# A change to a kernel

A Trainium2 kernel in raw Bass. Each change is traced through the code before it is run; then its result is given, and at the end why.

## The inputs

From the reference program:

~~~python
kernel_name = 'mk_vit_tower_d1_tok_img256_r4_701a72'
~~~

The reference program's inputs, by name, type and shape:

~~~text
x: float32 [2, 1, 1024, 64]
L0_tok_d_gamma_batched: float32 [1024, 1024]
L0_tok_Wq: float32 [64, 64]
L0_tok_bq: float32 [64]
L0_tok_Wk: float32 [64, 64]
L0_tok_bk: float32 [64]
L0_tok_Wv: float32 [64, 64]
L0_tok_bv: float32 [64]
L0_tok_Wo: float32 [64, 64]
L0_tok_bo: float32 [64]
L0_tok_prelu_a: float32 []
L0_attn_E: float32 [64, 256]
L0_attn_Dx: float32 [256, 64]
L0_attn_Dy: float32 [256, 64]
L0_ffn_gate_w: float32 [64, 8]
L0_ffn_gate_b: float32 [8]
L0_ffn_w1: float32 [8, 64, 256]
L0_ffn_b1: float32 [8, 256]
L0_ffn_w2: float32 [8, 256, 64]
L0_ffn_b2: float32 [8, 64]
~~~

## The kernel

This version passes the check below. Parts that the changes do not touch are left out, as marked.

~~~python
import concourse.bass as bass
from concourse import mybir
from contextlib import ExitStack
B, T, D = 2, 1024, 64
N = 256
NE, F = 8, 256
P = 128
NT = T // P
HALF = T // 2
CAP = (5 * B * T) // (4 * NE)
SLOTS = NE * CAP
KS = CAP // 64
PAIRS = NE // 2
DECAY = 0.97
TILE_DECAY = DECAY ** P
WARM = 6
LN_EPS, L1_EPS = 1e-5, 1e-12
BIG = 1e35
PARAMS = [("wo", 2 * D), ("bo", D), ("dxt", N), ("dyt", N), ("et", 2 * D), ("a", 1), ("b1", 2 * NE), ("b2", PAIRS * D), ("gate", 2 * NE), ("gb", NE)]
CONSTS = [("ident", P), ("ident97", P), ("upper", P), ("tri", P), ("near", P), ("prev", P),
          ("grow", 1), ("decay", 1), ("first", NT * NE), ("base", NT * NE), ("halves", 2)]
# ... lines 22 to 47 stand in the diff
    for name, width in table:
        out[name] = (at, at + width)
        at += width
    return out, at
PCOL, PWIDTH = columns(PARAMS)
CCOL, CWIDTH = columns(CONSTS)
def build(nc, xT, wa, gammaT, params, consts, w1, w2, out, slots_in, slots_out):
# ... lines 55 to 59 left out
    with ctx:
        def sb(name, shape, dt=f32):
            return ctx.enter_context(nc.sbuf_tensor(name, shape, dt))
        def pb(name, shape, dt=f32):
            return ctx.enter_context(nc.psum_tensor(name, shape, dt))
        def sem(name):
            return ctx.enter_context(nc.semaphore(name))
        def both(name, shape, dt=f32):
# ... lines 68 to 73 stand in the diff
        par = sb("par", [P, PWIDTH])
        cst = sb("cst", [P, CWIDTH])
        warm = sb("warm", [P, HALF], bf16)
        w1_sb = sb("w1_sb", [D, NE, F])
        w2_sb = sb("w2_sb", [P, NE, 2, D])
        ones = sb("ones", [P, 1])
        ones8 = sb("ones8", [P, NT])
        junk = sb("junk", [P, 1])
        big = sb("big", [P, P])
        zeros = sb("zeros", [P, SLOTS * D // P])
        tri_bf = sb("tri_bf", [P, P], bf16)
# ... lines 85 to 116 stand in the diff
        oh = both("oh", [P, NT, NE], bf16)
        slot_i = both("slot_i", [P, NT], i32)
# ... lines 119 to 147 stand in the diff
            return slice(i * HALF, (i + 1) * HALF)
        def over(col, n):
            return col.unsqueeze(2).to_broadcast([P, NT, n])
        d_x = [sem(f"d_x{b}") for b in range(B)]
# ... lines 152 to 154 left out
        d_xb = [sem(f"d_xb{p}") for p in range(PAIRS)]
# ... lines 156 to 162 left out
        s_ret, s_mix, s_y = sem("s_ret"), sem("s_mix"), sem("s_y")
# ... lines 164 to 166 left out
        s_vn, s_vt, s_vtev = sem("s_vn"), sem("s_vt"), sem("s_vtev")
        s_dx, s_u = sem("s_dx"), sem("s_u")
        s_usum, s_cm, s_m, s_beta = sem("s_usum"), sem("s_cm"), sem("s_m"), sem("s_beta")
# ... lines 170 to 172 left out
        s_wt, s_wtev = sem("s_wt"), sem("s_wtev")
        s_c, s_st = sem("s_c"), sem("s_st")
        s_a, s_aev = sem("s_a"), sem("s_aev")
        s_sa, s_saev = sem("s_sa"), sem("s_saev")
        s_dy, s_yy = sem("s_dy"), sem("s_yy")
        s_q, s_qsq, s_p = sem("s_q"), sem("s_qsq"), sem("s_p")
        s_h2, s_h2sq, s_h3 = sem("s_h2"), sem("s_h2sq"), sem("s_h3")
        s_h3t, s_h3tev = sem("s_h3t"), sem("s_h3tev")
        s_lg, s_lgev, s_dl, s_ex = sem("s_lg"), sem("s_lgev"), sem("s_dl"), sem("s_ex")
        s_oh, s_cum, s_cumev, s_slot = sem("s_oh"), sem("s_cum"), sem("s_cumev"), sem("s_slot")
        s_xt, s_xtev = sem("s_xt"), sem("s_xtev")
# ... lines 184 to 191 left out
        def _(sp):
            sp.dma_start(wa_sb[:, :], wa).then_inc(d_wa, 16)
            sp.dma_start(x_sb[0][:, :], xT[0]).then_inc(d_x[0], 16)
            for i in range(NT):
                sp.dma_start(gam[:, i, :], gammaT[i]).then_inc(d_gam[i], 16)
            sp.dma_start(par[:, :], params).then_inc(d_par, 16)
# ... lines 198 to 203 left out
            sp.wait_ge(d_scatter, 16 * B * NT)
            src = slots_in.rearrange("(g e p k) d -> g e p (k d)", g=2, e=PAIRS, p=64)
            for p in range(PAIRS):
                for g in range(2):
                    sp.dma_start(xb[64 * g:64 * g + 64, p, :, :].rearrange("p k d -> p (k d)"), src[g, p]).then_inc(d_xb[p], 16)
            dst = slots_out.rearrange("(g e p k) d -> g e p (k d)", g=2, e=PAIRS, p=64)
            for p in range(PAIRS):
                sp.wait_ge(s_yb, p + 1)
                for g in range(2):
                    sp.dma_start(dst[g, p], yb_sb[64 * g:64 * g + 64, p, :, :].rearrange("p k d -> p (k d)")).then_inc(d_yb, 16)
            for n, (b, first, tiles) in enumerate(GROUPS):
                sp.wait_ge(s_fin, n + 1)
                for f in range(2):
                    lo, hi = f * HALF + first // 2 * P, f * HALF + (first + tiles) // 2 * P
                    sp.dma_start(out[b, lo:hi, :].rearrange("(j p) d -> p j d", p=P),
                                 fin[b][:, first + f:first + tiles:2, :]).then_inc(d_out, 16)
            sp.wait_ge(d_out, 16 * 2 * len(GROUPS))
        @block.gpsimd
        def _(pool):
            nc.gpsimd.memset(warm[:, :], 0.0).then_inc(s_set, 1)
            nc.gpsimd.memset(zeros[:, :], 0.0).then_inc(s_set, 1)
            nc.gpsimd.memset(ones[:, :], 1.0).then_inc(s_set, 1)
# ... lines 226 to 237 stand in the diff
                pool.wait_ge(s_h3, b + 1)
                for j in range(NT):
# ... lines 240 to 248 stand in the diff
                for j in range(first, first + tiles):
                    nc.gpsimd.indirect_dma_start(
                        yg[b][:, j, :], None, slots_out[:, :],
                        bass.IndirectOffsetOnAxis(ap=slot_i[b][:, j:j + 1], axis=0),
                        bounds_check=SLOTS - 1, oob_is_err=False).then_inc(d_gather[n], 16)
        @block.scalar
        def _(act):
            fn = nc.scalar.activation
            def proj(b, i):
                act.wait_ge(s_proj, 5 * b + i + 1)
                dst = [q_sb[b][:, hs(0)], k_sb[b][:, hs(0)], q_sb[b][:, hs(1)], k_sb[b][:, hs(1)],
                       v_sb[b][:, :, :].rearrange("p j d -> p (j d)")][i]
                fn(dst, S[(21 * b + i) % 3][:, :], ACT.Copy).then_inc(s_projev, 1)
            def retained(b, i):
                act.wait_ge(s_gv, NT * (b + 1))
                fn(ret[b][:, :], R[:, :], ACT.Copy).then_inc(s_ret, 1)
            def half_root(b, k):
                c = col_sb[b]
                act.wait_ge(s_var[k], b + 1)
                fn(c[:, 30 + k, :], c[:, 25 + k, :], ACT.Sqrt, scale=0.25).then_inc(s_root[k], 1)
            def centre(b, i):
                act.wait_ge(s_hc, b + 1)
                fn(sq[b][:, :, :], hc[b][:, :, :], ACT.Square).then_inc(s_hsq, 1)
            def norm(b, k):
# ... lines 273 to 299 stand in the diff
                act.wait_ge(s_h2, b + 1)
                fn(sq[b][:, :, :], h2c[b][:, :, :], ACT.Square).then_inc(s_h2sq, 1)
# ... lines 302 to 308 stand in the diff
                    "chunk": chunk, "aT": aT_, "q": q, "h2": h2, "h3": h3_}
            for stage, b, i in ORDER:
                if stage in mine:
                    mine[stage](b, i)
            for b in range(B):
                act.wait_ge(s_dl, b + 1)
# ... lines 315 to 321 stand in the diff
                        act.wait_ge(s_dn, p - 1)
                    a = PCOL["b1"][0] + 2 * (p + PAIRS * g)
                    fn(hm[:, p % 2, g, 0, :], UPB[2 * g][:, 0:CAP], ACT.Relu, bias=par[:, a:a + 1]).then_inc(s_hma, 1)
        @block.vector
        def _(dve):
            count = [0]
            def link(ins):
                count[0] += 1
                ins.then_inc(s_chain, 1)
                dve.wait_ge(s_chain, count[0])
            tt, tsc, stt = nc.vector.tensor_tensor, nc.vector.tensor_scalar, nc.vector.scalar_tensor_tensor
            reduce = nc.vector.tensor_reduce
            def inverse_root(b, k, dst):
                c = col_sb[b]
# ... lines 336 to 338 left out
                link(tt(t, r0, v, ALU.mult))
                link(stt(t, t, 0.25, half, ALU.mult, ALU.add))
                link(nc.vector.reciprocal(dst, t))
            def score(b, i):
# ... lines 343 to 348 left out
                tt(gs[:, n % NG, :], S[(21 * b + 5 + i) % 3][:, :], gam[:, s, hs(f)], ALU.mult).then_inc(s_gs, 1)
            def retained(b, i):
# ... lines 351 to 354 left out
                nc.vector.tensor_copy(tri_bf[:, :], ccol("tri")).then_inc(s_bfc, 1)
                nc.vector.memset(ones_bf[:, :], 1.0).then_inc(s_bfc, 1)
                et = pcol("et").rearrange("p (c d) -> p c d", c=2)
                link(reduce(et_mean[:, :], et, AX, ALU.add))
                link(tsc(et_mean[:, :], et_mean[:, :], 1.0 / D, None, ALU.mult))
                tt(etc[:, :, :], et, et_mean[:, :].unsqueeze(2).to_broadcast([P, 2, D]), ALU.subtract).then_inc(s_etc, 1)
# ... lines 361 to 367 stand in the diff
            def centre(b, i):
                c = col_sb[b]
                link(reduce(c[:, 0, :], h[b][:, :, :], AX, ALU.add))
                link(tsc(c[:, 1, :], c[:, 0, :], 1.0 / D, None, ALU.mult))
                tt(hc[b][:, :, :], h[b][:, :, :], over(c[:, 1, :], D), ALU.subtract).then_inc(s_hc, 1)
            def norm(b, k):
                c = col_sb[b]
                if k == 0:
                    dve.wait_ge(s_hsq, b + 1)
                    link(reduce(c[:, 2, :], sq[b][:, :, :], AX, ALU.add))
                    tsc(c[:, 25, :], c[:, 2, :], 1.0 / D, LN_EPS, ALU.mult, ALU.add).then_inc(s_var[0], 1)
                    tsc(c[:, 3, :], c[:, 2, :], 1.0 / D, None, ALU.mult)
                    dve.wait_ge(s_var[0], b + 1)
                    inverse_root(b, 0, c[:, 4, :])
                    tt(vn[b][:, :, :], hc[b][:, :, :], over(c[:, 4, :], D), ALU.mult).then_inc(s_vn, 1)
                else:
                    link(tt(c[:, 5, :], c[:, 4, :], c[:, 4, :], ALU.mult))
                    link(tt(c[:, 5, :], c[:, 5, :], c[:, 3, :], ALU.mult))
                    tsc(c[:, 26, :], c[:, 5, :], LN_EPS, None, ALU.add).then_inc(s_var[1], 1)
                    dve.wait_ge(s_var[1], b + 1)
            def usum(b, i):
                c = col_sb[b]
                inverse_root(b, 1, c[:, 6, :])
# ... lines 391 to 402 stand in the diff
                link(tsc(c[:, 10, :], c[:, 10, :], L1_EPS, None, ALU.max))
                nc.vector.reciprocal(c[:, 11, :], c[:, 10, :]).then_inc(s_beta, 1)
                dve.wait_ge(s_beta, b + 1)
                link(stt(c[:, 20, :], c[:, 7, :], ccol("grow"), c[:, 11, :], ALU.mult, ALU.mult))
                tsc(c[:, 21, :], c[:, 20, :], TILE_DECAY, None, ALU.mult).then_inc(s_cl, 1)
                link(tsc(c[:, 12, :], c[:, 11, :], ccol("decay"), None, ALU.mult))
            def scan(b, i):
# ... lines 410 to 442 stand in the diff
                    inverse_root(b, 2, c[:, 15, :])
                    link(tt(c[:, 16, :], c[:, 12, :], c[:, 15, :], ALU.mult))
                    link(tt(c[:, 16, :], c[:, 16, :], c[:, 11, :], ALU.mult))
                    link(tt(c[:, 17, :], c[:, 16, :], c[:, 16, :], ALU.mult))
                    dve.wait_ge(s_qsq, b + 1)
                    link(reduce(c[:, 18, :], sq[b][:, :, :], AX, ALU.add))
                    link(tt(c[:, 18, :], c[:, 18, :], c[:, 17, :], ALU.mult))
                    tsc(c[:, 28, :], c[:, 18, :], 1.0 / D, LN_EPS, ALU.mult, ALU.add).then_inc(s_var[3], 1)
                    dve.wait_ge(s_var[3], b + 1)
# ... lines 452 to 458 stand in the diff
                tt(h2c[b][:, :, :], hc[b][:, :, :], pq[b][:, :, :], ALU.add).then_inc(s_h2, 1)
                dve.wait_ge(s_h2sq, b + 1)
                link(reduce(c[:, 22, :], sq[b][:, :, :], AX, ALU.add))
                tsc(c[:, 29, :], c[:, 22, :], 1.0 / D, LN_EPS, ALU.mult, ALU.add).then_inc(s_var[4], 1)
                dve.wait_ge(s_var[4], b + 1)
            def h3_(b, i):
                c = col_sb[b]
                inverse_root(b, 4, c[:, 23, :])
                tt(h3[b][:, :, :], h2c[b][:, :, :], over(c[:, 23, :], D), ALU.mult).then_inc(s_h3, 1)
            def gates(b, i):
# ... lines 469 to 475 stand in the diff
                dve.wait_ge(s_dl, b + 1)
                first = ccol("first").rearrange("p (j e) -> p j e", e=NE)
                link(stt(key[b][:, :, :], lg[b][:, :, :], 0.0, first, ALU.is_equal, ALU.mult))
                link(reduce(c[:, 37, :], key[b][:, :, :], AX, ALU.max))
                tt(oh[b][:, :, :], key[b][:, :, :], over(c[:, 37, :], NE), ALU.is_equal).then_inc(s_oh, 1)
                dve.wait_ge(s_oh, b + 1)
                base = ccol("base").rearrange("p (j e) -> p j e", e=NE)
                link(tt(key[b][:, :, :], oh[b][:, :, :], base, ALU.mult))
                link(reduce(c[:, 38, :], key[b][:, :, :], AX, ALU.add))
            def slots(b, i):
# ... lines 486 to 492 stand in the diff
                link(stt(c[:, 38, :], c[:, 39, :], -1.0, c[:, 38, :], ALU.add, ALU.add))
                link(tsc(c[:, 39, :], c[:, 39, :], float(CAP), float(2 * SLOTS), ALU.is_gt, ALU.mult))
                tt(slot_i[b][:, :], c[:, 38, :], c[:, 39, :], ALU.add).then_inc(s_slot, 1)
            def probabilities(b):
                c = col_sb[b]
                dve.wait_ge(s_ex, b + 1)
                link(reduce(c[:, 0, :], ex[b][:, :, :], AX, ALU.add))
                link(nc.vector.reciprocal(c[:, 2, :], c[:, 0, :]))
                link(tt(fin[b][:, :, :], h2c[b][:, :, :], over(c[:, 1, :], D), ALU.add))
            def hidden(p):
                for g in range(2):
                    dve.wait_ge(s_up, 4 * p + 2 * g + 2)
                    if p >= 2:
                        dve.wait_ge(s_dn, p - 1)
                    a = PCOL["b1"][0] + 2 * (p + PAIRS * g) + 1
                    tsc(hm[:, p % 2, g, 1, :], UPB[2 * g + 1][:, 0:CAP], par[:, a:a + 1], 0.0, ALU.add, ALU.max).then_inc(s_hmd, 1)
            def result(p):
# ... lines 510 to 516 stand in the diff
                t4 = slice(first, first + tiles)
                y, pos, mask, rep = yg[b][:, t4, :], fpos[:, 0:tiles, :], fmask[:, 0:tiles, :], frep[:, 0:tiles, :]
                z = fin[b][:, t4, :]
                dve.wait_ge(d_gather[n], 16 * tiles)
                link(tt(y, y, c[:, 2, t4].unsqueeze(2).to_broadcast([P, tiles, D]), ALU.mult))
                link(tsc(pos, y, 0.0, None, ALU.max))
                link(stt(y, y, 0.0, pos, ALU.min, ALU.add))
                tsc(rep, y, 1e4, -1e4, ALU.min, ALU.max)
                link(tsc(mask, y, 0.0, 0.0, ALU.mult, ALU.is_equal))
                link(nc.vector.copy_predicated(rep, mask, y))
                tt(z, z, rep, ALU.add).then_inc(s_fin, 1)
            link(nc.vector.memset(ones8[:, :], 1.0))
            mine = {"score": score, "retained": retained, "prelu": prelu, "centre": centre, "norm": norm, "usum": usum,
                    "clamp": clamp, "scan": scan, "at": at, "chunk": chunk, "aT": aT_, "dy": dy, "q": q, "h2": h2, "h3": h3_,
                    "gate": gates, "slots": slots}
            for stage, b, i in ORDER:
                if stage in mine:
                    mine[stage](b, i)
            for b in range(B):
                probabilities(b)
            for p in range(PAIRS):
# ... lines 538 to 540 left out
            result(PAIRS - 1)
            for n, (b, first, tiles) in enumerate(GROUPS):
                finish(n, b, first, tiles)
        @block.tensor
        def _(pe):
            mm = nc.tensor.matmul
# ... lines 547 to 554 left out
            def proj(b, i):
# ... lines 556 to 560 left out
                if i < 4:
                    mm(S[n % 3][:, :], wa_sb[:, (i % 2) * P:(i % 2 + 1) * P], x_sb[b][:, hs(i // 2)],
                       start=True, stop=True).then_inc(s_proj, 1)
                else:
                    for j in range(NT):
                        last = mm(S[n % 3][:, j * D:(j + 1) * D], x_sb[b][:, ts(j)], wa_sb[:, 4 * D:5 * D], start=True, stop=True)
                    last.then_inc(s_proj, 1)
            def retained_part(b, s):
# ... lines 569 to 571 left out
                for f in range(2):
                    last = mm(R[D * f:D * f + D, :], v_sb[b][:, s, :], gs[:, (16 * b + 2 * s + f) % NG, :],
                              start=(s == 0), stop=(s == NT - 1))
                last.then_inc(s_gv, 1)
            def score(b, i):
# ... lines 577 to 581 left out
                mm(S[n % 3][:, :], k_sb[b][D * f:D * f + D, ts(s)], q_sb[b][D * f:D * f + D, hs(f)],
# ... lines 583 to 585 left out
            def retained(b, i):
                retained_part(b, NT - 1)
            def wo(b, i):
                pe.wait_ge(s_ret, b + 1)
                if b == 0:
# ... lines 591 to 635 stand in the diff
                pe.wait_ge(s_w, 4 * b + 2 * i + 2)
                if i == 0:
                    pe.wait_ge(s_u, 4 * b + 1)
                if i == 1:
# ... lines 640 to 646 stand in the diff
                if g >= 2:
                    pe.wait_ge(s_wtev, 4 * b + g - 1)
                else:
                    pe.wait_ge(s_w, 4 * b + 4)
# ... lines 651 to 657 stand in the diff
                    pe.wait_ge(s_att, 2 * b + 2)
                if j in (1, 3):
                    turned(b, j // 2 + 2)
                if j < NT - 1:
                    pe.wait_ge(s_lb, 2 * b + 1)
                    pe.wait_ge(s_wtev, 4 * b + j // 2 + 1)
# ... lines 664 to 673 stand in the diff
                    pe.wait_ge(s_st, (NT - 1) * b + j)
                    for c in range(2):
                        last = mm(dst, state[b][:, j, c * D:(c + 1) * D], w[b][:, c, ts(j)], start=False, stop=(c == 1))
                if j == NT - 1:
                    last.then_inc(s_a, 1)
            def aT_(b, i):
# ... lines 680 to 686 stand in the diff
                    pe.wait_ge(s_aev, 2 * b + 2)
                    pe.wait_ge(s_wtev, 4 * b + 4)
                if n == 3:
# ... lines 690 to 696 stand in the diff
                pe.wait_ge(s_etc, 1)
                pe.wait_ge(s_saev, b + 1)
                pe.wait_ge(s_yy, 4 * b + 4)
# ... lines 700 to 738 stand in the diff
            for stage, b, i in ORDER:
                if stage in mine:
                    mine[stage](b, i)
            def slots_turned(p):
                pe.wait_ge(d_xb[p], 32)
# ... lines 744 to 750 stand in the diff
                for g in range(2):
                    for c in range(2):
                        if p > 0:
                            pe.wait_ge(s_hma if c == 0 else s_hmd, 2 * (p - 1) + g + 1)
                        mm(UPB[2 * g + c][:, 0:CAP], w1_sb[:, p + PAIRS * g, ts(c)], xbT[:, p, :, g, :],
                           start=True, stop=True).then_inc(s_up, 1)
            def down(p):
                pe.wait_ge(s_hma, 2 * p + 2)
# ... lines 759 to 765 stand in the diff
                            last = mm(bank[64 * g:64 * g + 64, k * D:(k + 1) * D], hm[:, p % 2, g, c, k * D:(k + 1) * D],
                                      w2_sb[:, p + PAIRS * g, c, :], start=(c == 0), stop=(c == 1))
                last.then_inc(s_dn, 1)
            pe.wait_ge(s_h3tev, B)
            pe.wait_ge(s_cumev, B)
            pe.wait_ge(s_lgev, B)
            pe.wait_ge(s_gs, 16 * B)
            pe.wait_ge(s_ret, B)
# ... lines 774 to 776 left out
            for p in range(PAIRS):
                up(p)
                if p + 1 < PAIRS:
# ... lines 780 to 782 left out
            down(PAIRS - 1)
def constants(np):
# ... lines 785 to 788 left out
    put("ident", (s == t))
    put("ident97", DECAY * (s == t))
# ... lines 791 to 803 left out
def kernel(**inputs):
# ... lines 805 to 816 left out
    def put(name, value, hi=P):
# ... lines 818 to 841 left out
    slots_in = nc.dram_tensor("slots_in", (SLOTS, D), f32, kind="Internal").ap()
    slots_out = nc.dram_tensor("slots_out", (SLOTS, D), f32, kind="Internal").ap()
# ... lines 844 to 846 left out
~~~

## The check

Each version is built for the chip and then run in the instruction-level simulator with its race detector on. The run must end, and the outputs must be finite and agree with the reference within bounds. A version can fail by a data race, a semaphore race, a deadlock, NaN or inf, wrong values, a read of memory that it has not written, or a refusal by the build. The simulator fills memory that was never written with NaN and refuses most reads of bytes that still belong to an earlier tile.

## Change 1, to the kernel above

~~~diff
--- before.py
+++ after.py
@@ -22,26 +22,28 @@
 def place(tau):
     return 2 * (tau % 4) + tau // 4
 GROUPS = [(0, 0, 4), (0, 4, 4), (1, 0, 4), (1, 4, 2), (1, 6, 2)]
+RECURRENCE = ([("wo", 0, 9), ("prelu", 0, 20), ("centre", 0, 20), ("norm", 0, 30), ("norm", 1, 5), ("vt", 0, 16)]
+              + [("dx", n, 9) for n in range(4)]
+              + [("usum", 0, 40), ("clamp", 0, 22), ("beta", 0, 32), ("scan", 0, 13), ("at", 0, 26), ("scan", 1, 13), ("at", 1, 24),
+                 ("wt", 0, 7), ("wt", 1, 7)]
+              + [("chunk", j, 12) for j in range(NT)] + [("aT", 0, 20)] + [("dy", n, 9) for n in range(4)]
+              + [("q", 0, 45), ("q", 1, 20), ("h2", 0, 22), ("h3", 0, 40), ("gate", 0, 30), ("slots", 0, 15)])
+MIXING_START = 10
+MIXING_FILL = 11
 def program_order():
-    def mixing(b):
-        out = [("proj", b, i) for i in range(5)]
-        out += [("score", b, i) for i in range(2 * NT)]
-        return out + [("retained", b, 0)]
-    def recurrence(b):
-        return ([("wo", b, 0), ("prelu", b, 0), 2, ("centre", b, 0), 2, ("norm", b, 0), 2, ("norm", b, 1), 1, ("vt", b, 0), 1]
-                + [("dx", b, n) for n in range(4)] + [1, ("usum", b, 0), 1, ("clamp", b, 0), 1, ("beta", b, 0), 1]
-                + [("scan", b, 0), ("at", b, 0), ("scan", b, 1), ("at", b, 1), ("wt", b, 0), ("wt", b, 1)]
-                + sum([[("chunk", b, j)] + [1] * (j % 2) for j in range(NT)], [])
-                + [("aT", b, 0), 1] + [("dy", b, n) for n in range(4)] + [1, ("q", b, 0), 1, ("q", b, 1), 2, ("h2", b, 0), 2]
-                + [("h3", b, 0), 1, ("gate", b, 0), 1, ("slots", b, 0)])
-    order = mixing(0)
-    fill = mixing(1)
-    for stage in recurrence(0):
-        if isinstance(stage, int):
-            order, fill = order + fill[:stage], fill[stage:]
-        else:
-            order.append(stage)
-    return order + fill + [stage for stage in recurrence(1) if not isinstance(stage, int)]
+    mixing = [[("proj", b, i) for i in range(5)] + [("score", b, i) for i in range(2 * NT)] + [("retained", b, 0)] for b in range(B)]
+    at, timed = 0, []
+    for name, i, share in RECURRENCE:
+        timed.append((at, (name, 0, i)))
+        at += share
+    at = MIXING_START
+    for stage in mixing[1]:
+        timed.append((at, stage))
+        at += MIXING_FILL
+    for name, i, share in RECURRENCE:
+        timed.append((at, (name, 1, i)))
+        at += share
+    return mixing[0] + [stage for _, stage in sorted(timed, key=lambda entry: entry[0])]
 ORDER = program_order()
 def columns(table):
     at, out = 0, {}
@@ -68,6 +70,18 @@
             return [sb(f"{name}_{b}", shape, dt) for b in range(B)]
         def shared(name, shape, dt=f32):
             return [sb(name, shape, dt)] * B
+        def small(name):
+            lo = small_used[0] * NT * D
+            small_used[0] += 1
+            return [sb(name, [P, NT, D]), late[:, lo:lo + NT * D].rearrange("p (j d) -> p j d", d=D)]
+        def flat(name):
+            lo = small_used[0] * HALF
+            small_used[0] += 1
+            return [sb(name, [P, HALF]), late[:, lo:lo + HALF]]
+        def in_gamma(name, shape, lo, pattern, **sizes):
+            chunks = shape[1] * shape[2] // T
+            view = gam[:, lo:lo + chunks, :] if pattern is None else gam[:, lo:lo + chunks, :].rearrange("p a t -> p (a t)").rearrange(pattern, **sizes)
+            return [sb(name, shape), view]
         x_sb = both("x_sb", [D + 1, T])
         wa_sb = sb("wa_sb", [D + 1, 5 * D])
         gam = sb("gam", [P, NT, T])
@@ -85,32 +99,28 @@
         ones_bf = sb("ones_bf", [P, P], bf16)
         etc = sb("etc", [P, 2, D])
         et_mean = sb("et_mean", [P, 2])
+        late = sb("late", [P, 15 * HALF])
+        small_used = [0]
+        xb_at, xbT_at, hm_at, yb_at = 0, PAIRS * KS * D, 3 * PAIRS * KS * D, 3 * PAIRS * KS * D + 8 * CAP
+        xb = late[:, 0:xbT_at].rearrange("p (a k d) -> p a k d", a=PAIRS, k=KS)
+        xbT = late[0:D, xbT_at:hm_at].rearrange("p (a k g s) -> p a k g s", a=PAIRS, k=KS, g=2)
+        hm = late[:, hm_at:yb_at].rearrange("p (a g c t) -> p a g c t", a=2, g=2, c=2)
+        yb_sb = late[:, yb_at:yb_at + PAIRS * KS * D].rearrange("p (a k d) -> p a k d", a=PAIRS, k=KS)
         q_sb = shared("q_sb", [P, T])
         k_sb = shared("k_sb", [P, T])
         v_sb = shared("v_sb", [P, NT, D])
         NG = 6
         gs = sb("gs", [P, NG, HALF])
-        ret = shared("ret", [P, HALF])
-        y1 = shared("y1", [P, NT, D])
-        y2 = shared("y2", [P, NT, D])
-        h = shared("h", [P, NT, D])
-        hc = shared("hc", [P, NT, D])
-        sq = shared("sq", [P, NT, D])
-        vn = shared("vn", [P, NT, D])
-        lb = shared("lb", [P, NT, D])
-        lbc = shared("lbc", [P, NT, D])
-        vT = shared("vT", [P, HALF])
-        w = shared("w_all", [P, 2, T])
-        wT = shared("wT", [P, NT, 2 * P])
-        att = shared("att", [P, NT, P])
-        state = shared("state", [P, NT, 2 * D])
-        aT = shared("aT", [P, HALF])
-        aT2 = shared("aT2", [P, HALF])
-        yT = shared("yT", [P, 2, T])
-        pq = shared("pq", [P, NT, D])
+        ret, vT, aT, aT2, h3T = flat("ret"), flat("vT"), flat("aT"), flat("aT2"), flat("h3T")
+        y1, h, hc, sq, vn, lb, lbc, pq = (small(n) for n in ("y1", "h", "hc", "sq", "vn", "lb", "lbc", "pq"))
+        y2 = [sq[b] for b in range(B)]
+        w = in_gamma("w_all", [P, 2, T], 0, None)
+        yT = in_gamma("yT", [P, 2, T], 2, None)
+        wT = in_gamma("wT", [P, NT, 2 * P], 4, "p (j n) -> p j n", n=2 * P)
+        att = in_gamma("att", [P, NT, P], 6, "p (j t) -> p j t", t=P)
+        state = in_gamma("state", [P, NT, 2 * D], 7, "p (j t) -> p j t", t=2 * D)
         h2c = both("h2c", [P, NT, D])
         h3 = both("h3", [P, NT, D])
-        h3T = shared("h3T", [P, HALF])
         lg = both("lg", [P, NT, NE])
         ex = both("ex", [P, NT, NE])
         key = both("key", [P, NT, NE])
@@ -119,29 +129,29 @@
         yg = both("yg", [P, NT, D])
         NC = 40
         col_sb = both("col_sb", [P, NC, NT])
-        xb = sb("xb", [P, PAIRS, KS, D])
-        xbT = sb("xbT", [D, PAIRS, KS, 2, D])
-        hm = sb("hm", [P, 2, 2, 2, CAP])
-        yb_sb = sb("yb_sb", [P, PAIRS, KS, D])
         fin = both("fin", [P, NT, D])
         fpos = sb("fpos", [P, 4, D])
         fmask = sb("fmask", [P, 4, D], i32)
         frep = sb("frep", [P, 4, D])
-        S = [pb(f"S{i}", [P, HALF]) for i in range(3)]
+        ring2 = pb("S01", [P, T])
+        S2 = pb("S2", [P, HALF])
+        S = [ring2[:, 0:HALF], ring2[:, HALF:T], S2[:, :]]
         R = pb("R", [P, HALF])
-        M0 = pb("M0", [P, HALF])
-        M3 = pb("M3", [P, HALF])
-        AB = pb("AB", [P, T])
-        ABh = [AB[:, 0:HALF], AB[:, HALF:T]]
+        M0 = [pb("M0", [P, HALF]), S2]
+        M3 = [pb("M3", [P, HALF]), R]
+        AB = [pb("AB", [P, T]), ring2]
+        ABh = [[AB[b][:, 0:HALF], AB[b][:, HALF:T]] for b in range(B)]
         def pcol(name, lo=0, hi=P):
             a, z = PCOL[name]
             return par[lo:hi, a:z]
         def ccol(name):
             a, z = CCOL[name]
             return cst[:, a:z]
-        DXB = [M0[:, :], M3[:, :], ABh[0], ABh[1]]
-        DYB = [ABh[0], ABh[1], M0[:, :], ABh[0]]
-        UPB = [S[0], S[1], S[2], M0]
+        DXB = [[M0[b][:, :], M3[b][:, :], ABh[b][0], ABh[b][1]] for b in range(B)]
+        DYB = [[ABh[b][0], ABh[b][1], M0[b][:, :], ABh[b][0]] for b in range(B)]
+        UPB = [S[0], S[1], S[2], M0[0][:, :]]
+        DNB = [R, M3[0]]
+        XTB = AB[0]
         def ts(j):
             return slice(j * P, (j + 1) * P)
         def hs(i):
@@ -226,12 +236,12 @@
             nc.gpsimd.memset(big[:, :], BIG).then_inc(s_set, 1)
             for b in range(B):
                 nc.gpsimd.memset(yg[b][:, :, :], 0.0).then_inc(s_set, 1)
-            def scaled_l(b):
+            def scaled_l(b, i):
                 c = col_sb[b]
                 pool.wait_ge(s_cl, b + 1)
                 nc.gpsimd.tensor_tensor(lbc[b][:, :, :], hc[b][:, :, :], over(c[:, 21, :], D), ALU.mult).then_inc(s_lb, 1)
                 nc.gpsimd.tensor_tensor(lb[b][:, :, :], hc[b][:, :, :], over(c[:, 20, :], D), ALU.mult).then_inc(s_lb, 1)
-            def scatter(b):
+            def scatter(b, i):
                 if b == 0:
                     pool.wait_ge(d_zero, 16)
                 pool.wait_ge(s_slot, b + 1)
@@ -240,9 +250,10 @@
                     nc.gpsimd.indirect_dma_start(
                         slots_in[:, :], bass.IndirectOffsetOnAxis(ap=slot_i[b][:, j:j + 1], axis=0),
                         h3[b][:, j, :], None, bounds_check=SLOTS - 1, oob_is_err=False).then_inc(d_scatter, 16)
-            for b in range(B):
-                scaled_l(b)
-                scatter(b)
+            mine = {"clamp": scaled_l, "slots": scatter}
+            for stage, b, i in ORDER:
+                if stage in mine:
+                    mine[stage](b, i)
             pool.wait_ge(s_set, SET_YG)
             pool.wait_ge(d_yb, 16 * 2 * PAIRS)
             for n, (b, first, tiles) in enumerate(GROUPS):
@@ -273,27 +284,27 @@
                 half_root(b, k)
             def vt(b, i):
                 act.wait_ge(s_vt, b + 1)
-                fn(vT[b][:, :], ABh[0], ACT.Copy).then_inc(s_vtev, 1)
+                fn(vT[b][:, :], ABh[b][0], ACT.Copy).then_inc(s_vtev, 1)
             def dx(b, n):
                 act.wait_ge(s_dx, 4 * b + n + 1)
-                fn(w[b][:, n // 2, hs(n % 2)], DXB[n], ACT.Relu).then_inc(s_u, 1)
+                fn(w[b][:, n // 2, hs(n % 2)], DXB[b][n], ACT.Relu).then_inc(s_u, 1)
             def turned(b, g):
                 act.wait_ge(s_wt, 4 * b + g + 1)
                 tiles = 2 if g < 3 else 1
                 fn(wT[b][:, 2 * g:2 * g + tiles, :].rearrange("p j n -> p (j n)"),
-                   ABh[g % 2][:, 0:tiles * 2 * P], ACT.Copy).then_inc(s_wtev, 1)
+                   ABh[b][g % 2][:, 0:tiles * 2 * P], ACT.Copy).then_inc(s_wtev, 1)
             def chunk(b, j):
                 if j in (1, 3):
                     turned(b, j // 2 + 2)
             def aT_(b, i):
                 act.wait_ge(s_a, b + 1)
-                fn(aT2[b][:, :], M0[:, :], ACT.Square).then_inc(s_aev, 1)
-                fn(aT[b][:, :], M0[:, :], ACT.Copy).then_inc(s_aev, 1)
+                fn(aT2[b][:, :], M0[b][:, :], ACT.Square).then_inc(s_aev, 1)
+                fn(aT[b][:, :], M0[b][:, :], ACT.Copy).then_inc(s_aev, 1)
                 half_root(b, 2)
             def q(b, i):
                 if i == 0:
                     act.wait_ge(s_q, b + 1)
-                    fn(sq[b][:, :, :].rearrange("p j d -> p (j d)"), M3[:, :], ACT.Square).then_inc(s_qsq, 1)
+                    fn(sq[b][:, :, :].rearrange("p j d -> p (j d)"), M3[b][:, :], ACT.Square).then_inc(s_qsq, 1)
                 else:
                     half_root(b, 3)
             def h2(b, i):
@@ -302,7 +313,7 @@
             def h3_(b, i):
                 half_root(b, 4)
                 act.wait_ge(s_h3t, b + 1)
-                fn(h3T[b][:, :], ABh[0], ACT.Copy).then_inc(s_h3tev, 1)
+                fn(h3T[b][:, :], ABh[b][0], ACT.Copy).then_inc(s_h3tev, 1)
             act.wait_ge(s_set, SET_WARM)
             fn(junk[:, :], warm[:, 0:1], ACT.Sqrt)
             mine = {"proj": proj, "retained": retained, "centre": centre, "norm": norm, "vt": vt, "dx": dx, "wt": turned,
@@ -315,7 +326,7 @@
                 fn(ex[b][:, :, :], lg[b][:, :, :], ACT.Exp).then_inc(s_ex, 1)
             for p in range(PAIRS):
                 act.wait_ge(s_xt, p + 1)
-                fn(xbT[:, p, :, :, :].rearrange("d k g s -> d (k g s)"), AB[0:D, 0:2 * CAP], ACT.Copy).then_inc(s_xtev, 1)
+                fn(xbT[:, p, :, :, :].rearrange("d k g s -> d (k g s)"), XTB[0:D, 0:2 * CAP], ACT.Copy).then_inc(s_xtev, 1)
                 for g in range(2):
                     act.wait_ge(s_up, 4 * p + 2 * g + 1)
                     if p >= 2:
@@ -361,7 +372,7 @@
             def prelu(b, i):
                 dve.wait_ge(s_mix, b + 1)
                 bo = pcol("bo").unsqueeze(1).to_broadcast([P, NT, D])
-                tt(y1[b][:, :, :], M0[:, :].rearrange("p (j d) -> p j d", d=D), bo, ALU.add).then_inc(s_y, 1)
+                tt(y1[b][:, :, :], M0[b][:, :].rearrange("p (j d) -> p j d", d=D), bo, ALU.add).then_inc(s_y, 1)
                 dve.wait_ge(s_y, b + 1)
                 link(tsc(y2[b][:, :, :], y1[b][:, :, :], 0.0, pcol("a"), ALU.min, ALU.mult))
                 link(stt(h[b][:, :, :], y1[b][:, :, :], 0.0, y2[b][:, :, :], ALU.max, ALU.add))
@@ -391,12 +402,12 @@
                 link(tt(c[:, 7, :], c[:, 4, :], c[:, 6, :], ALU.mult))
                 dve.wait_ge(s_usum, b + 1)
                 cm = c[:, 8, :].rearrange("p (f j) -> p j f", f=2)
-                link(tsc(cm, M3[:, 0:NT].rearrange("p (j f) -> p j f", f=2), 1.0 / L1_EPS, 1.0, ALU.mult, ALU.min))
+                link(tsc(cm, M3[b][:, 0:NT].rearrange("p (j f) -> p j f", f=2), 1.0 / L1_EPS, 1.0, ALU.mult, ALU.min))
                 nc.vector.tensor_tensor_scan(c[:, 9, :], ones8[:, :], c[:, 8, :], 0.0, ALU.mult, ALU.add).then_inc(s_cm, 1)
             def clamp(b, i):
                 c = col_sb[b]
-                U = M3[:, 0:NT]
-                M = M3[:, NT:2 * NT].rearrange("p (f j) -> p j f", f=2)
+                U = M3[b][:, 0:NT]
+                M = M3[b][:, NT:2 * NT].rearrange("p (f j) -> p j f", f=2)
                 dve.wait_ge(s_m, b + 1)
                 link(tsc(c[:, 10, :].rearrange("p (j f) -> p j f", f=2), M, 1.0, DECAY, ALU.min, ALU.mult))
                 link(tt(c[:, 10, :], U, c[:, 10, :], ALU.add))
@@ -410,33 +421,33 @@
                 dve.wait_ge(s_abc, b + 1)
                 lo, hi = (1, HALF) if i == 0 else (HALF, T)
                 for n in range(2):
-                    nc.vector.tensor_tensor_scan(w[b][:, n, lo:hi], AB[:, lo - 1:hi - 1], w[b][:, n, lo:hi],
+                    nc.vector.tensor_tensor_scan(w[b][:, n, lo:hi], AB[b][:, lo - 1:hi - 1], w[b][:, n, lo:hi],
                                                  w[b][:, n, lo - 1:lo], ALU.mult, ALU.add).then_inc(s_w, 1)
             def at(b, i):
                 mask = ccol("upper").unsqueeze(1).to_broadcast([P, 4, P])
                 dve.wait_ge(s_at, 2 * b + i + 1)
-                src = (M0 if i == 0 else M3)[:, :].rearrange("p (j t) -> p j t", t=P)
+                src = (M0 if i == 0 else M3)[b][:, :].rearrange("p (j t) -> p j t", t=P)
                 tt(att[b][:, 4 * i:4 * i + 4, :], src, mask, ALU.mult).then_inc(s_att, 1)
             def chunk(b, j):
                 if j == NT - 1:
                     return
                 dve.wait_ge(s_c, (NT - 1) * b + j + 1)
                 if j == 0:
-                    nc.vector.tensor_copy(state[b][:, 1, :], M3[:, 0:2 * D]).then_inc(s_st, 1)
+                    nc.vector.tensor_copy(state[b][:, 1, :], M3[b][:, 0:2 * D]).then_inc(s_st, 1)
                 else:
                     dve.wait_ge(s_st, (NT - 1) * b + j)
-                    stt(state[b][:, j + 1, :], state[b][:, j, :], TILE_DECAY, M3[:, 0:2 * D],
+                    stt(state[b][:, j + 1, :], state[b][:, j, :], TILE_DECAY, M3[b][:, 0:2 * D],
                         ALU.mult, ALU.add).then_inc(s_st, 1)
             def aT_(b, i):
                 c = col_sb[b]
                 link(tt(c[:, 13, :], c[:, 12, :], c[:, 12, :], ALU.mult))
                 dve.wait_ge(s_sa, b + 1)
-                tt(c[:, 14, :], c[:, 13, :], M3[:, 0:NT], ALU.mult).then_inc(s_saev, 1)
+                tt(c[:, 14, :], c[:, 13, :], M3[b][:, 0:NT], ALU.mult).then_inc(s_saev, 1)
                 dve.wait_ge(s_saev, b + 1)
                 tsc(c[:, 27, :], c[:, 14, :], 1.0 / D, LN_EPS, ALU.mult, ALU.add).then_inc(s_var[2], 1)
             def dy(b, n):
                 dve.wait_ge(s_dy, 4 * b + n + 1)
-                stt(yT[b][:, n // 2, hs(n % 2)], DYB[n], 0.0, w[b][:, n // 2, hs(n % 2)], ALU.max, ALU.mult).then_inc(s_yy, 1)
+                stt(yT[b][:, n // 2, hs(n % 2)], DYB[b][n], 0.0, w[b][:, n // 2, hs(n % 2)], ALU.max, ALU.mult).then_inc(s_yy, 1)
             def q(b, i):
                 c = col_sb[b]
                 if i == 0:
@@ -452,7 +463,7 @@
                 else:
                     inverse_root(b, 3, c[:, 19, :])
                     link(tt(c[:, 19, :], c[:, 19, :], c[:, 16, :], ALU.mult))
-                    tt(pq[b][:, :, :], M3[:, :].rearrange("p (j d) -> p j d", d=D), over(c[:, 19, :], D), ALU.mult).then_inc(s_p, 1)
+                    tt(pq[b][:, :, :], M3[b][:, :].rearrange("p (j d) -> p j d", d=D), over(c[:, 19, :], D), ALU.mult).then_inc(s_p, 1)
             def h2(b, i):
                 c = col_sb[b]
                 dve.wait_ge(s_p, b + 1)
@@ -469,7 +480,7 @@
                 c = col_sb[b]
                 dve.wait_ge(s_lg, b + 1)
                 gb = pcol("gb").unsqueeze(1).to_broadcast([P, NT, NE])
-                tt(lg[b][:, :, :], M3[:, 0:NT * NE].rearrange("p (j e) -> p j e", e=NE), gb, ALU.add).then_inc(s_lgev, 1)
+                tt(lg[b][:, :, :], M3[b][:, 0:NT * NE].rearrange("p (j e) -> p j e", e=NE), gb, ALU.add).then_inc(s_lgev, 1)
                 dve.wait_ge(s_lgev, b + 1)
                 link(reduce(c[:, 24, :], lg[b][:, :, :], AX, ALU.max))
                 tt(lg[b][:, :, :], lg[b][:, :, :], over(c[:, 24, :], NE), ALU.subtract).then_inc(s_dl, 1)
@@ -486,7 +497,7 @@
                 c = col_sb[b]
                 dve.wait_ge(s_cum, b + 1)
                 v4 = "p (j f) e -> p j f e"
-                tt(key[b][:, :, :].rearrange(v4, f=2), M0[:, 0:NT * NE].rearrange("p (f j e) -> p j f e", f=2, e=NE),
+                tt(key[b][:, :, :].rearrange(v4, f=2), M0[b][:, 0:NT * NE].rearrange("p (f j e) -> p j f e", f=2, e=NE),
                    oh[b][:, :, :].rearrange(v4, f=2), ALU.mult).then_inc(s_cumev, 1)
                 dve.wait_ge(s_cumev, b + 1)
                 link(reduce(c[:, 39, :], key[b][:, :, :], AX, ALU.add))
@@ -510,7 +521,7 @@
                 dve.wait_ge(s_dn, p + 1)
                 a = PCOL["b2"][0] + p * D
                 b2 = par[:, a:a + D].unsqueeze(1).to_broadcast([P, KS, D])
-                src = (R if p % 2 == 0 else M3)[:, 0:CAP].rearrange("p (k d) -> p k d", d=D)
+                src = DNB[p % 2][:, 0:CAP].rearrange("p (k d) -> p k d", d=D)
                 tt(yb_sb[:, p, :, :], src, b2, ALU.add).then_inc(s_yb, 1)
             def finish(n, b, first, tiles):
                 c = col_sb[b]
@@ -591,45 +602,39 @@
                     pe.wait_ge(d_par, 16)
                     pe.wait_ge(d_cst, 16)
                     pe.wait_ge(s_set, SET_BIG)
-                else:
-                    pe.wait_ge(s_cumev, b)
                 for j in range(4):
-                    last = mm(M0[:, ts(j)], ret[b][:, ts(j)], pcol("wo"), start=True, stop=True)
+                    last = mm(M0[b][:, ts(j)], ret[b][:, ts(j)], pcol("wo"), start=True, stop=True)
                 last.then_inc(s_mix, 1)
             def vt(b, i):
                 pe.wait_ge(s_vn, b + 1)
-                if b > 0:
-                    pe.wait_ge(s_h3tev, b)
                 for j in range(4):
-                    last = nc.tensor.transpose(ABh[0][:, ts(j)], vn[b][:, 2 * j:2 * j + 2, :].rearrange("p f d -> p (f d)"), ccol("ident"))
+                    last = nc.tensor.transpose(ABh[b][0][:, ts(j)], vn[b][:, 2 * j:2 * j + 2, :].rearrange("p f d -> p (f d)"), ccol("ident"))
                 last.then_inc(s_vt, 1)
             def dx(b, n):
                 if n == 0:
                     pe.wait_ge(s_vtev, b + 1)
                 if n == 0:
                     pe.wait_ge(s_y, b + 1)
-                if n == 1 and b > 0:
-                    pe.wait_ge(s_lgev, b)
                 a = PCOL["dxt"][0] + n // 2 * P
                 f = n % 2
-                mm(DXB[n], par[D * f:D * f + D, a:a + P], vT[b][D * f:D * f + D, :], start=True, stop=True).then_inc(s_dx, 1)
+                mm(DXB[b][n], par[D * f:D * f + D, a:a + P], vT[b][D * f:D * f + D, :], start=True, stop=True).then_inc(s_dx, 1)
             def usum(b, i):
                 pe.wait_ge(s_u, 4 * b + 4)
                 for tau in range(NT):
                     for c in range(2):
-                        last = mm(M3[:, place(tau):place(tau) + 1], w[b][:, c, ts(tau)], ones[:, :], start=(c == 0), stop=(c == 1))
+                        last = mm(M3[b][:, place(tau):place(tau) + 1], w[b][:, c, ts(tau)], ones[:, :], start=(c == 0), stop=(c == 1))
                 last.then_inc(s_usum, 1)
             def clamp(b, i):
                 pe.wait_ge(s_cm, b + 1)
                 cm, run = col_sb[b][:, 8, :], col_sb[b][:, 9, :]
-                mm(M3[:, NT:2 * NT], ccol("near"), cm, start=True, stop=False)
-                mm(M3[:, NT + 1:2 * NT], ccol("prev"), cm[:, 0:NT - 1], start=False, stop=False)
-                mm(M3[:, NT + 2:2 * NT], big[:, :], run[:, 0:NT - 2], start=False, stop=True).then_inc(s_m, 1)
+                mm(M3[b][:, NT:2 * NT], ccol("near"), cm, start=True, stop=False)
+                mm(M3[b][:, NT + 1:2 * NT], ccol("prev"), cm[:, 0:NT - 1], start=False, stop=False)
+                mm(M3[b][:, NT + 2:2 * NT], big[:, :], run[:, 0:NT - 2], start=False, stop=True).then_inc(s_m, 1)
             def beta(b, i):
                 pe.wait_ge(s_beta, b + 1)
                 for tau in range(NT):
                     k = place(tau)
-                    last = mm(ABh[tau // 4][:, ts(tau % 4)], col_sb[b][:, 11, k:k + 1].to_broadcast([P, P]), ccol("ident97"),
+                    last = mm(ABh[b][tau // 4][:, ts(tau % 4)], col_sb[b][:, 11, k:k + 1].to_broadcast([P, P]), ccol("ident97"),
                               start=True, stop=True)
                 last.then_inc(s_abc, 1)
             def at(b, i):
@@ -640,7 +645,7 @@
                     pe.wait_ge(s_beta, b + 1)
                 for tau in range(4 * i, 4 * i + 4):
                     for c in range(2):
-                        last = mm((M0 if i == 0 else M3)[:, ts(tau % 4)], w[b][:, c, ts(tau)], w[b][:, c, ts(tau)],
+                        last = mm((M0 if i == 0 else M3)[b][:, ts(tau % 4)], w[b][:, c, ts(tau)], w[b][:, c, ts(tau)],
                                   start=(c == 0), stop=(c == 1))
                 last.then_inc(s_at, 1)
             def turned(b, g):
@@ -651,7 +656,7 @@
                 for j in range(2 * g, min(2 * g + 2, NT - 1)):
                     for c in range(2):
                         at_ = (j % 2) * 2 * P + c * P
-                        last = nc.tensor.transpose(ABh[g % 2][:, at_:at_ + P], w[b][:, c, ts(j)], ccol("ident"))
+                        last = nc.tensor.transpose(ABh[b][g % 2][:, at_:at_ + P], w[b][:, c, ts(j)], ccol("ident"))
                 last.then_inc(s_wt, 1)
             def chunk(b, j):
                 if j == 0:
@@ -664,10 +669,10 @@
                     if j > 0:
                         pe.wait_ge(s_st, (NT - 1) * b + j)
                     for c in range(2):
-                        last = mm(M3[:, c * D:(c + 1) * D], wT[b][:, j, ts(c)], lbc[b][:, place(j), :], start=True, stop=True)
+                        last = mm(M3[b][:, c * D:(c + 1) * D], wT[b][:, j, ts(c)], lbc[b][:, place(j), :], start=True, stop=True)
                     last.then_inc(s_c, 1)
                 f = j // 4
-                dst = M0[D * f:D * f + D, ts(j % 4)]
+                dst = M0[b][D * f:D * f + D, ts(j % 4)]
                 pe.wait_ge(s_lb, 2 * b + 2)
                 last = mm(dst, lb[b][:, place(j), :], att[b][:, j, :], start=True, stop=(j == 0))
                 if j > 0:
@@ -680,7 +685,7 @@
                 pe.wait_ge(s_aev, 2 * b + 1)
                 pe.wait_ge(s_st, (NT - 1) * (b + 1))
                 for j in range(4):
-                    last = mm(M3[:, 2 * j:2 * j + 2], aT2[b][:, ts(j)], ccol("halves"), start=True, stop=True)
+                    last = mm(M3[b][:, 2 * j:2 * j + 2], aT2[b][:, ts(j)], ccol("halves"), start=True, stop=True)
                 last.then_inc(s_sa, 1)
             def dy(b, n):
                 if n == 0:
@@ -690,7 +695,7 @@
                     pe.wait_ge(s_yy, 4 * b + 1)
                 a = PCOL["dyt"][0] + n // 2 * P
                 f = n % 2
-                mm(DYB[n], par[D * f:D * f + D, a:a + P], aT[b][D * f:D * f + D, :], start=True, stop=True).then_inc(s_dy, 1)
+                mm(DYB[b][n], par[D * f:D * f + D, a:a + P], aT[b][D * f:D * f + D, :], start=True, stop=True).then_inc(s_dy, 1)
             def q(b, i):
                 if i == 1:
                     return
@@ -700,39 +705,39 @@
                 for tau in range(NT):
                     for c in range(2):
                         k = place(tau)
-                        last = mm(M3[:, k * D:(k + 1) * D], yT[b][:, c, ts(tau)], etc[:, c, :], start=(c == 0), stop=(c == 1))
+                        last = mm(M3[b][:, k * D:(k + 1) * D], yT[b][:, c, ts(tau)], etc[:, c, :], start=(c == 0), stop=(c == 1))
                 last.then_inc(s_q, 1)
             def h3_(b, i):
                 pe.wait_ge(s_h3, b + 1)
                 for j in range(4):
-                    last = nc.tensor.transpose(ABh[0][:, ts(j)], h3[b][:, 2 * j:2 * j + 2, :].rearrange("p f d -> p (f d)"), ccol("ident"))
+                    last = nc.tensor.transpose(ABh[b][0][:, ts(j)], h3[b][:, 2 * j:2 * j + 2, :].rearrange("p f d -> p (f d)"), ccol("ident"))
                 last.then_inc(s_h3t, 1)
             def gates(b, i):
                 pe.wait_ge(s_h3tev, b + 1)
                 pe.wait_ge(s_p, b + 1)
                 pe.wait_ge(s_qsq, b + 1)
                 for j in range(4):
-                    last = mm(M3[:, 2 * j * NE:(2 * j + 2) * NE], h3T[b][:, ts(j)], pcol("gate"), start=True, stop=True)
+                    last = mm(M3[b][:, 2 * j * NE:(2 * j + 2) * NE], h3T[b][:, ts(j)], pcol("gate"), start=True, stop=True)
                 last.then_inc(s_lg, 1)
             def slots(b, i):
                 pe.wait_ge(s_bfc, 2)
                 pe.wait_ge(s_oh, b + 1)
-                terms = [(M0[:, 0:NT * NE].rearrange("p (f j e) -> p f j e", f=2, e=NE), tri_bf,
+                terms = [(M0[b][:, 0:NT * NE].rearrange("p (f j e) -> p f j e", f=2, e=NE), tri_bf,
                           oh[b][:, :, :].rearrange("p (j f) e -> p f j e", f=2))]
                 for tau in range(NT - 1):
                     k, n = place(tau), NT - 1 - tau
-                    terms.append((M0[:, (tau + 1) * NE:NT * NE].rearrange("p (j e) -> p j e", e=NE), ones_bf,
+                    terms.append((M0[b][:, (tau + 1) * NE:NT * NE].rearrange("p (j e) -> p j e", e=NE), ones_bf,
                                   oh[b][:, k:k + 1, :].to_broadcast([P, n, NE])))
                 for a in range(b):
                     for k in range(NT):
-                        terms.append((M0[:, 0:NT * NE].rearrange("p (j e) -> p j e", e=NE), ones_bf,
+                        terms.append((M0[b][:, 0:NT * NE].rearrange("p (j e) -> p j e", e=NE), ones_bf,
                                       oh[a][:, k:k + 1, :].to_broadcast([P, NT, NE])))
                 for n, (dst, lhs, rhs) in enumerate(terms):
                     last = mm(dst, lhs[:, :], rhs, start=(n == 0), stop=(n == len(terms) - 1))
                 last.then_inc(s_cum, 1)
             pe.wait_ge(s_set, SET_WARM)
             for i in range(WARM):
-                mm(M0[:, :], warm[:, 0:P], warm[:, :], start=True, stop=True)
+                mm(M0[0][:, :], warm[:, 0:P], warm[:, :], start=True, stop=True)
             mine = {"proj": proj, "score": score, "retained": retained, "wo": wo, "vt": vt, "dx": dx, "usum": usum, "clamp": clamp,
                     "beta": beta, "at": at, "wt": turned, "chunk": chunk, "aT": aT_, "dy": dy, "q": q, "h3": h3_,
                     "gate": gates, "slots": slots}
@@ -744,7 +749,7 @@
                 if p >= 1:
                     pe.wait_ge(s_xtev, p)
                 for k in range(KS):
-                    last = nc.tensor.transpose(AB[0:D, k * P:(k + 1) * P], xb[:, p, k, :], ccol("ident"))
+                    last = nc.tensor.transpose(XTB[0:D, k * P:(k + 1) * P], xb[:, p, k, :], ccol("ident"))
                 last.then_inc(s_xt, 1)
             def up(p):
                 pe.wait_ge(s_xtev, p + 1)
@@ -759,7 +764,7 @@
                 pe.wait_ge(s_hmd, 2 * p + 2)
                 if p >= 2:
                     pe.wait_ge(s_yb, p - 1)
-                bank = R if p % 2 == 0 else M3
+                bank = DNB[p % 2]
                 for k in range(KS):
                     for c in range(2):
                         for g in range(2):
~~~

### Trace

1. Hunks in order.
- `program_order` becomes a timed merge, so the two batches' recurrences interleave.
- Helpers `small`, `flat` and `in_gamma` give batch 1 views into `late` and `gam`.
- The SBUF list adds `late` and carves `xb`, `xbT`, `hm`, `yb_sb` from it. `y2` aliases `sq`.
- PSUM: `S01` (2 banks), `S2`, `R`, `M0`, `M3`, `AB` (2 banks). Batch 1 takes S2, R and ring2 as its M0, M3 and AB.
- Pool follows ORDER: `scaled_l` at clamp, `scatter` at slots.
- ACT, DVE and PE index banks by `b`.
- PE loses three waits: `s_cumev` in wo, `s_h3tev` in vt, `s_lgev` in dx.
- The expert phase uses `UPB`, `DNB`, `XTB`.

2. Order values. The RECURRENCE shares place wo at 0, vt 84, dx 100, usum 136, clamp 176, beta 198, scan0 230, at0 243, scan1 269, at1 282, wt0 306, chunk0 320, aT 416, dy 436, q 472, h2 537, h3 559, gate 599, slots 629. Mixing of batch 1 has 5+16+1 = 22 entries from 10 at pitch 11, so `retained` sits at 241 and batch 1's wo at 252. All mixing of batch 1 therefore precedes its recurrence, and batch 1 then runs 252 behind batch 0.

3. Do cumulative counters still name the right batch? `s_wtev` is raised in wt0, wt1, chunk1 and chunk3. For batch 0 that spans 306 to 356, and batch 1 starts at 558. `s_w` spans 230 to 269 against 482. `s_st` ends before 416 against 572. `s_aev`, `s_yy` and `s_u` are clusters far shorter than 252. Waits such as `s_st, (NT - 1) * b + j` keep their meaning, and each semaphore keeps its single producing engine, apart from DMA ones.

4. Could the interleave deadlock? The sharp case is Pool. Chunk 0 of batch 1 (572) waits `s_lb` for 3 while slots of batch 0 is at 629. The old Pool order put scatter(0) before scaled_l(1), which would have held `s_lb` back until slots(0). The new loop puts clamp(1) at 428, ahead of slots(0). Its `s_cl` wait is met by the DVE's clamp of the same stage. Checking the others: ACT `turned` waits on `s_wt` from PE's same stage. DVE q(0) waits `s_qsq`, from ACT's q(0), from PE's q(0). Every printed wait points to an earlier stage or to one engine's earlier part of the same stage, so no cycle shows.

5. PSUM count: 2+1+1+1+1+2 = 8 banks of 2 KiB. S01 is allocated first and AB last at banks 6 and 7, so each half is exactly one bank and each 512-column matmul stays inside one.

6. Who still reads S2 when batch 1's wo writes it? The last score has n = 21+5+15 = 41, and 41 % 3 = 2, so it is S2. The DVE multiply reads it and raises `s_gs`. The printed tail of `retained_part` uses that `gs` slot and raises `s_gv`, though its opening waits are left out. ACT waits `s_gv, NT * (b + 1)`, copies R and raises `s_ret`. PE wo waits `s_ret, b + 1`. That also clears R for dx n=1. S0 (n=39) and S1 (n=40) have earlier DVE readers, covered by the same chain. The three removed waits guarded batch 0's reads of M0, AB and M3, and batch 1 no longer writes those.

7. Within batch 1, are bank reuses still guarded? usum waits `s_u` 8 before writing R, after ACT emptied dx. Beta follows `s_beta`, downstream of that. aT waits `s_st` 14 before writing R. dy waits `s_aev` 4 and `s_wtev` 8. q waits `s_yy` 8, so h3's transpose into S0 and slots' writes into S2 follow all the dy reads. gates waits `s_p` and `s_qsq`. Accumulations with `start=False` follow a `start=True` on the same columns. No second group is open in the same bank and quadrant.

8. The `late` arithmetic. CAP = 5·2·1024/32 = 320, KS = 5. xb spans 0 to 1280, xbT to 3840, hm to 6400, yb to 7680 = 15·512, which fits exactly. Batch 1 slots of 512: ret 0, vT 1, aT 2, aT2 3, h3T 4, y1 5, h 6, hc 7, sq 8, vn 9, lb 10, lbc 11, pq 12, ending at 6656. SBUF: the four carved buffers were 30720 B, the same as `late`, and `y2` disappears, so the total falls.

9. xb over ret, vT and half of aT. SP waits `d_scatter` for 256, which needs `s_slot` 2. Before that, the DVE waited `s_dy` 8 (PE finished reading aT) and earlier waits cover wo and dx. Ordered.

10. xbT over aT, aT2, h3T, y1, h and part of hc. ACT writes after `s_xt`, which PE raises after `s_cumev` and `s_lgev` reach 2. PE's own reads of h3T in gates are covered by `s_lg` and then `s_lgev`. The Pool reads of hc were waited through `s_lb` 4, and the DVE read in h2 precedes `s_h3`. Closed.

11. hm over hc's tail, sq, vn, lb, lbc and pq; yb over pq's tail. Writers wait `s_up`. sq was last read by h2's linked reduce, lb and lbc by PE chunks before `s_a`, and pq by the `s_h2` instruction. All lie upstream of `s_slot`.

12. gam views: w 0..2, yT 2..4, wT 4..6 (8·256 = 2048), att 6 (1024), state 7 (1024), disjoint and exactly sized. Does any gam read remain when ACT writes w[1]? The last multiply by gam is score(1,15), whose `s_gs` feeds `s_gv`, `s_ret`, wo and dx. The gam loads precede those reads; the exact `d_gam` wait is in lines left out.

13. `y2 = sq`: prelu writes y2 linked, then `h` reads it linked. ACT's Square waits `s_hc`, which comes later. Each side of the pair is a plain [P, NT, D] access.

14. Expert phase. UPB is S0, S1, S2, M0[0]: `s_h3tev` 2 covers ABh[1][0], `s_yy` 8 in q covers S1, `s_cumev` 2 covers S2 and M0[0]. DNB is R and M3[0], covered by `s_lgev` 2. XTB is AB[0], covered by `s_h3tev`. Operand types are unchanged, and indexing a view with `[:, :]` remains legal.

15. Weighing: no fault was found in the printed lines. The riskiest access is batch 1's wo writing S2 and its w landing in gam while scores could be live. `pe.wait_ge(s_ret, b + 1)` closes both. What remains open is the unprinted waits. The forecast is that it passes.

Verdict before the run: it passes the check (chance of passing: 87 in 100).

### Result

The version passed the check.

## Why change 1 passed

A near version deadlocked:

~~~text
DeadlockException: Deadlock detected!
simulate(): machine quiescent with 18 timeline(s) still parked — deadlock:
  core 0 I-119: parked on SemWait { wait: SyncWait { sync_type: semaphore, id: 191, ant_name: Some("s_slot"), wait_mode: sem_ge_imm, wait_value: Some(1), wait_reg: None }, receive_overhead_ns: 8 }
  core 0 I-1406: parked on SemWait { wait: SyncWait { sync_type: semaphore, id: 163, ant_name: Some("s_lb"), wait_mode: sem_ge_imm, wait_value: Some(3), wait_reg: None }, receive_overhead_ns: 12 }
[cut]
~~~

From that version to this one:

~~~diff
--- before.py
+++ after.py
@@ -237,10 +237,10 @@
             for b in range(B):
                 nc.gpsimd.memset(yg[b][:, :, :], 0.0).then_inc(s_set, 1)
-            def scaled_l(b):
+            def scaled_l(b, i):
                 c = col_sb[b]
                 pool.wait_ge(s_cl, b + 1)
                 nc.gpsimd.tensor_tensor(lbc[b][:, :, :], hc[b][:, :, :], over(c[:, 21, :], D), ALU.mult).then_inc(s_lb, 1)
                 nc.gpsimd.tensor_tensor(lb[b][:, :, :], hc[b][:, :, :], over(c[:, 20, :], D), ALU.mult).then_inc(s_lb, 1)
-            def scatter(b):
+            def scatter(b, i):
                 if b == 0:
                     pool.wait_ge(d_zero, 16)
@@ -251,7 +251,8 @@
                         slots_in[:, :], bass.IndirectOffsetOnAxis(ap=slot_i[b][:, j:j + 1], axis=0),
                         h3[b][:, j, :], None, bounds_check=SLOTS - 1, oob_is_err=False).then_inc(d_scatter, 16)
-            for b in range(B):
-                scaled_l(b)
-                scatter(b)
+            mine = {"clamp": scaled_l, "slots": scatter}
+            for stage, b, i in ORDER:
+                if stage in mine:
+                    mine[stage](b, i)
             pool.wait_ge(s_set, SET_YG)
             pool.wait_ge(d_yb, 16 * 2 * PAIRS)
~~~

The place most likely to break was Pool's in-order queue under the new stage order. By the printed shares, clamp of batch 1 falls at 428, chunk 0 of batch 1 at 572 and slots of batch 0 at 629. PE therefore meets `pe.wait_ge(s_lb, 2 * b + 1)` for batch 1, value 3, before it runs gate and slots of batch 0.

In the near version Pool ran `scaled_l(b)` and `scatter(b)` per batch. After batch 0's `scaled_l`, `s_lb` stands at 2, and `scatter(0)` parks at `pool.wait_ge(s_slot, b + 1)`, value 1. That increment needs batch 0's slots matmuls, which PE has not reached. The third `s_lb` increment sits behind the parked scatter. The message shows both ends: I-119 parked on `s_slot` 1 and I-1406 on `s_lb` 3. It does not name the engines; that they are Pool and PE is likely, from the code.

The passing version walks `for stage, b, i in ORDER` with `mine = {"clamp": scaled_l, "slots": scatter}`, so batch 1's `scaled_l` precedes batch 0's `scatter`. The deciding rule comes from the code and the message: where each engine takes its instructions in order, an increment that another engine waits for must not stand behind a wait that needs that engine's later instructions. The kernel before the change kept the old Pool loop safely, because `program_order` appended all of `recurrence(1)` after `recurrence(0)`.

On a chip. No chip run of this version is shown, and a pass in the simulator leaves that open.

The trace in hindsight. The forecast was right. Step 4 decided it: it took `s_lb` reaching 3 at chunk 0 of batch 1 (572) against slots of batch 0 (629), and saw that the old Pool order would have held it back. The near run confirms exactly that wait pair. The recounted stage times, eight PSUM banks, 7680 columns of `late` and the `gam` views agree with the code. The clean run also settles, for the simulator, the aliasing doubts of steps 6 to 14. Steps 6 and 12 rested partly on left-out opening waits of `retained_part` and `score` and on the `d_gam` wait.

To carry over. When the stages of two batches are interleaved on some engines, check every engine's instruction order, Pool's included, against the merged order: a loop left batch by batch can park on a late semaphore ahead of an increment that an earlier stage of the other batch needs.
